# A change to a kernel

A Trainium2 kernel in Tile for eight cores. Each change is traced through the code before it is run; then its result is given, and at the end why.

## The inputs

From the reference program:

~~~python
kernel_name = 'mk_seq_preln_d1_jaxref_r4_5e5b03'
~~~

The reference program's inputs, by name, type and shape, before any split over the cores:

~~~text
L0_attn_hidden_states: bfloat16 [2, 2048, 256]
L0_attn_Wq: bfloat16 [256, 256]
L0_attn_bq: bfloat16 [256]
L0_attn_Wk: bfloat16 [256, 256]
L0_attn_bk: bfloat16 [256]
L0_attn_Wv: bfloat16 [256, 256]
L0_attn_bv: bfloat16 [256]
L0_attn_Wo: bfloat16 [768, 256]
L0_attn_bo: bfloat16 [256]
L0_attn_Wg: bfloat16 [256, 3]
L0_attn_bg: bfloat16 [3]
L0_attn_Wc: bfloat16 [1024, 256]
L0_attn_bc: bfloat16 [256]
L0_attn_Ws: bfloat16 [256, 1]
L0_attn_bs: bfloat16 [1]
L0_ffn_ln1_w: bfloat16 [256]
L0_ffn_ln2_w: bfloat16 [256]
L0_ffn_wqkv: bfloat16 [384, 256]
L0_ffn_wo: bfloat16 [256, 256]
L0_ffn_gate_w: bfloat16 [8, 256]
L0_ffn_w13: bfloat16 [8, 1024, 256]
L0_ffn_w2: bfloat16 [8, 256, 512]
~~~

## The kernel

This version passes the check below. Parts that the changes do not touch are left out, as marked.

~~~python
import numpy as np
import ml_dtypes
from concourse import mybir
import concourse.bass as bass
F32 = mybir.dt.float32
BF = mybir.dt.bfloat16
F16 = mybir.dt.float16
AF = mybir.ActivationFunctionType
AL = mybir.AluOpType
AX = mybir.AxisListType
P = 128
NEG = -1.0e30
GROUP = [list(range(8))]
def input_shard_spec():
    return {
        "L0_attn_hidden_states": ("core_a", None, None),
        "L0_ffn_w13": (("core_a", "core_b", "hbm"), None, None),
        "L0_ffn_w2": (("core_a", "core_b", "hbm"), None, None),
    }
def _constants(nc):
    f32 = np.float32
    bf16 = ml_dtypes.bfloat16
# ... lines 23 to 46 left out
    pp = np.arange(P)
# ... lines 48 to 51 left out
    c["pcol"] = np.arange(P, dtype=f32)[:, None].copy()
    return {n: nc.inline_tensor(v, name="cst_" + n) for n, v in c.items()}
def kernel(tc, ins, outs):
    nc = tc.nc
    V, S, G, T, SP = nc.vector, nc.scalar, nc.gpsimd, nc.tensor, nc.sync
# ... lines 57 to 60 left out
    x = ins["L0_attn_hidden_states"][0]
    g_in = {k[3:]: (v[:, :] if len(v.shape) == 2 else v[:] if len(v.shape) == 1 else v[:, :, :]) for k, v in ins.items()}
    from contextlib import ExitStack
    with tc.sbuf_pool(name="per", bufs=1) as per, ExitStack() as es0:
        s0 = es0.enter_context(tc.sbuf_pool(name="s0", bufs=1))
        wk = es0.enter_context(tc.sbuf_pool(name="wk", bufs=2))
        xall = s0.tile([P, 16, 256], BF, name="xall")
        for q4 in range(4):
            (SP if q4 % 2 == 0 else S).dma_start(
                out=xall[:, 4 * q4:4 * q4 + 4, :],
                in_=x[512 * q4:512 * q4 + 512, :].rearrange("(k p) d -> p k d", p=P))
        def cload(n, shape, dt, eng=SP):
            t = (per if n in ("ident_f", "ident_h", "delta", "fold") else s0).tile(shape, dt, name="c_" + n)
            eng.dma_start(out=t[:], in_=cst[n][:, :])
            return t
        def wload(n, k, m, eng=SP):
            t = s0.tile([P, k, m], BF, name="w_" + n)
            eng.dma_start(out=t[:], in_=g_in[n].rearrange("(k p) m -> p k m", p=P))
            return t
# ... lines 80 to 88 left out
        xo = s0.tile([P, 4, 256], BF, name="xo")
        xv = x.rearrange("(t c j r) d -> c j r t d", t=4, c=4, j=4, r=32)
        for c in range(4):
            SP.dma_start(out=xo[32 * c:32 * c + 32, :, :],
                         in_=xv[c, bass.ds(jj, 1), :, :, :].rearrange("o r t d -> (o r) t d"))
        par = jj // 2
        wmask = cload("wmask", [P, 256], F32)
        ones_b = cload("ones_b", [P, P], BF)
        colsb = s0.tile([P, 6, 2], BF, name="colsb")
        for n_, nm in enumerate(["attn_bq", "attn_bv", "attn_bc", "ffn_ln1_w", "ffn_ln2_w"]):
            SP.dma_start(out=colsb[:, n_, :], in_=g_in[nm].rearrange("(k p) -> p k", p=P))
        bo_b = s0.tile([P, 256], BF, name="bo_b")
        SP.dma_start(out=bo_b[:], in_=g_in["attn_bo"].partition_broadcast(P))
        bg_b = s0.tile([P, 3], BF, name="bg_b")
        SP.dma_start(out=bg_b[:], in_=g_in["attn_bg"].partition_broadcast(P))
        Wg = wload("attn_Wg", 2, 3)
        pcol = cload("pcol", [P, 1], F32)
# ... lines 106 to 109 left out
        rope = s0.tile([P, 4, 32], F32, name="rope")
        SP.dma_start(out=rope[:], in_=cst["rope"][bass.ds(jj, 1), :, :].rearrange("o p (t k) -> p (o t) k", t=4))
        delta = cload("delta", [P, P], BF)
        fold = cload("fold", [P, 64], F32)
        maskv = per.tile([P, P], BF, name="maskv")
        SP.dma_start(out=maskv[:], in_=cst["maskv"][bass.ds(jj, 1), :, :].rearrange("o p k -> p (o k)"))
        gw = s0.tile([8, 256], BF, name="gw")
        SP.dma_start(out=gw[:], in_=g_in["ffn_gate_w"])
        w13r = s0.tile([P, 8, 256], BF, name="w13r")
        SP.dma_start(out=w13r[:], in_=g_in["ffn_w13"][0].rearrange("(k p) m -> p k m", p=P))
        w2r = s0.tile([P, 2, 512], BF, name="w2r")
        SP.dma_start(out=w2r[:], in_=g_in["ffn_w2"][0].rearrange("(k p) m -> p k m", p=P))
        cols = per.tile([P, 6, 2], F32, name="cols")
        V.tensor_copy(out=cols[:, 0:5, :], in_=colsb[:, 0:5, :])
        bcc, ln1c, ln2c = [cols[:, i, :] for i in (2, 3, 4)]
        eps5 = per.tile([P, 1], F32, name="eps5")
        V.memset(eps5[:], 1e-5)
        def rsqrt(out, v, n, tag):
            I32 = mybir.dt.int32
            y0 = wk.tile([P, n], I32, name="y0_" + tag)
            V.tensor_scalar(out=y0[:], in0=v.bitcast(I32), scalar1=1, scalar2=None, op0=AL.logical_shift_right)
            V.tensor_scalar(out=y0[:], in0=y0[:], scalar1=-1.0, scalar2=1597463007.0, op0=AL.mult, op1=AL.add)
            y = y0[:].bitcast(F32)
            for it in range(3):
                q = wk.tile([P, n], F32, name="yq_" + tag)
                V.tensor_mul(out=q[:], in0=y, in1=y)
                V.scalar_tensor_tensor(out=q[:], in0=q[:], scalar=-0.5, in1=v, op0=AL.mult, op1=AL.mult)
                V.scalar_tensor_tensor(out=out if it == 2 else y, in0=q[:], scalar=1.5, in1=y,
                                       op0=AL.add, op1=AL.mult)
        def stats(src, n, tag):
            st = wk.tile([P, n, 6], F32, name="st_" + tag)
            for k in range(n):
                V.bn_stats(out=st[:, k, :], in_=src(k))
            if n == 1:
                mv = s0.tile([P, 2], F32, name="mv_" + tag)
                V.bn_aggr(out=mv[:], in_=st[:, 0, :])
                return mv[:, 0:1], mv[:, 1:2]
            mu = s0.tile([P, n], F32, name="mu_" + tag)
            var = s0.tile([P, n], F32, name="var_" + tag)
            d = wk.tile([P, n], F32, name="d_" + tag)
# ... lines 150 to 156 left out
        def rstd_of(var, n, eps, tag):
            e = wk.tile([P, n], F32, name="ve_" + tag)
            V.tensor_scalar(out=e[:], in0=var[:], scalar1=eps, scalar2=None, op0=AL.add)
            r = s0.tile([P, n], F32, name="rstd_" + tag)
            rsqrt(r[:], e[:], n, tag)
            return r
        def norm(eng, out, in_, mu, rstd, k):
            eng.tensor_scalar(out=out, in0=in_, scalar1=mu[:, k:k + 1], scalar2=rstd[:, k:k + 1],
                              op0=AL.subtract, op1=AL.mult)
        with tc.psum_pool(name="ps0", bufs=1) as ps0:
            def pf(name="pf"):
                return ps0.tile([P, 512], F32, name="pf", tag="pf", bufs=3)
            def pb():
                return ps0.tile([P, 1024], BF, name="pb", tag="pb", bufs=2)
            def ph():
                return ps0.tile([P, 1024], F16, name="ph", tag="pb", bufs=2)
            def pc():
                return ps0.tile([P, 512], F32, name="pc", tag="pc", bufs=2)
            def psel():
                return ps0.tile([P, 512], F32, name="psel", tag="psel", bufs=1)
            def wtrans(dst, src, nk, nm):
                for m in range(nm):
                    pt = pb()
                    for k in range(nk):
                        T.transpose(out=pt[:, 128 * k:128 * k + 128], in_=src[:, k, 128 * m:128 * m + 128],
                                    identity=ident_b[:])
                    S.copy(out=dst[:, m, :], in_=pt[:, 0:nk * 128])
            def hilo(dst_hi, dst_lo, src, bias=None):
                if bias is None:
                    S.copy(out=dst_hi, in_=src)
                    V.tensor_sub(out=dst_lo, in0=src, in1=dst_hi)
                else:
                    S.activation(out=dst_hi, in_=src, func=AF.Identity, bias=bias)
                    V.scalar_tensor_tensor(out=dst_lo, in0=src, scalar=bias, in1=dst_hi,
                                           op0=AL.add, op1=AL.subtract)
            WqT = s0.tile([P, 2, 256], BF, name="WqT")
            WkT = s0.tile([P, 2, 256], BF, name="WkT")
            WvT = s0.tile([P, 2, 256], BF, name="WvT")
            wtrans(WqT, Wq, 2, 2)
            wtrans(WkT, Wk, 2, 2)
            A = s0.tile([P, 2, 2, 256], F16, name="A")
# ... lines 198 to 204 left out
            cu = s0.tile([P, 2], F32, name="cu")
# ... lines 206 to 211 left out
            wsq = s0.tile([P, 2], BF, name="wsq")
# ... lines 213 to 216 left out
            nrm = s0.tile([P, 1], F32, name="nrm")
            V.tensor_scalar(out=nrm[:], in0=pt[:, 0:1], scalar1=1e-30, scalar2=None, op0=AL.add)
            lo = s0.tile([P, 1], F32, name="lo0")
            step = s0.tile([P, 1], F32, name="step0")
# ... lines 221 to 224 left out
            hT = s0.tile([P, 2, 2, 2048], F16, name="hT")
            for hf2 in range(2):
                mu, var = stats(lambda k: xall[:, 8 * hf2 + k, :], 8, f"all{hf2}")
                rstd = rstd_of(var, 8, 1e-5, f"all{hf2}")
                nmr = s0.tile([P, 8], F32, name=f"nmr{hf2}")
                V.scalar_tensor_tensor(out=nmr[:], in0=mu[:], scalar=-1.0, in1=rstd[:], op0=AL.mult, op1=AL.mult)
                for q4 in (2 * hf2, 2 * hf2 + 1):
                    pts = [pf(), pf()]
                    for kk in range(4):
                        k = 4 * q4 + kk
                        hf = wk.tile([P, 256], F32, name="hf", bufs=5)
                        if kk == 1:
                            S.activation(out=hf[:], in_=xall[:, k, :], func=AF.Identity,
                                         scale=rstd[:, k % 8:k % 8 + 1], bias=nmr[:, k % 8:k % 8 + 1])
                        else:
                            norm(G if kk == 3 else V, hf[:], xall[:, k, :], mu, rstd, k % 8)
                        for cc in range(2):
                            T.transpose(out=pts[cc][:, 128 * kk:128 * kk + 128], in_=hf[:, 128 * cc:128 * cc + 128],
# ... lines 243 to 246 left out
            TERMS = ((0, 0), (1, 0), (0, 1))
            def uproj(dst, src, n, c0, pf=pf):
                for m in range(2):
                    pt_ = pf()
                    i = 0
                    for cc in range(2):
                        for a_, b_ in TERMS:
                            T.matmul(pt_[:, 0:n], lhsT=A[:, cc, a_, 128 * m:128 * m + 128], rhs=src(cc, b_),
                                     start=(i == 0), stop=(i == 5))
                            i += 1
                    hilo(dst[:, m, 0, c0:c0 + n], dst[:, m, 1, c0:c0 + n], pt_[:, 0:n], cu[:, m:m + 1])
            def scores(dst, uT_, q0, nq, keyT):
                i = 0
                for cc in range(2):
                    for a_, b_ in TERMS:
                        T.matmul(dst, lhsT=uT_[:, cc, a_, q0:q0 + nq], rhs=keyT(cc, b_),
                                 start=(i == 0), stop=(i == 5))
                        i += 1
            def woproj(dst, oT_, q0, nq, w_):
                i = 0
                for cc in range(2):
                    for a_, b_ in TERMS:
                        T.matmul(dst, lhsT=oT_[:, cc, a_, q0:q0 + nq], rhs=B[:, w_, cc, b_, :],
                                 start=(i == 0), stop=False)
                        i += 1
                for b_ in range(2):
                    T.matmul(dst, lhsT=one_h[:, 0:nq], rhs=cbr[:, w_, b_, :], start=False, stop=(b_ == 1))
            def small_att(nq, nk, uX, keyT, ktok, oX, tag, pf=pf):
                nb = nk // 128
                s_ = pf()
                scores(s_[0:nq, 0:nk], uX, 0, nq, keyT)
                mx = wk.tile([P, 1], F32, name="a_mx" + tag)
                V.tensor_reduce(out=mx[0:nq], in_=s_[0:nq, 0:nk], axis=AX.X, op=AL.max)
                V.tensor_scalar(out=mx[0:nq], in0=mx[0:nq], scalar1=-0.25, scalar2=None, op0=AL.mult)
                pe_ = s0.tile([P, nk], F32, name="a_pe" + tag)
                sm_ = wk.tile([P, 1], F32, name="a_sum" + tag)
# ... lines 283 to 285 left out
                pbt = s0.tile([P, nk], F16, name="a_pb" + tag)
                V.tensor_scalar(out=pbt[0:nq], in0=pe_[0:nq], scalar1=sm_[0:nq], scalar2=None, op0=AL.mult)
                tp = ph()
                for kb in range(nb):
                    T.transpose(out=tp[:, kb * nq:(kb + 1) * nq], in_=pbt[0:nq, 128 * kb:128 * kb + 128],
                                identity=ident_h[0:nq, 0:nq])
                pT = s0.tile([P, nb * nq], F16, name="a_pT" + tag)
                S.copy(out=pT[:], in_=tp[:, 0:nb * nq])
                o_ = pf()
                for m in range(2):
                    for kb in range(nb):
                        T.matmul(o_[:, m * nq:(m + 1) * nq], lhsT=ktok(kb)[:, 128 * m:128 * m + 128],
                                 rhs=pT[:, kb * nq:(kb + 1) * nq], start=(kb == 0), stop=(kb == nb - 1))
                hilo(oX[:, :, 0, :], oX[:, :, 1, :], o_[:, 0:2 * nq].rearrange("p (m q) -> p m q", m=2))
            Wsb = s0.tile([P, 2, P], BF, name="Wsb")
            V.tensor_copy(out=Wsb[:], in_=Ws[:].broadcast_to([P, 2, P]))
            sbc = s0.tile([P, 2048], F32, name="sbc", tag="t20")
# ... lines 303 to 311 left out
            scol = s0.tile([P, 16], F32, name="scol")
            tmp = s0.tile([P, 16, P], F32, name="seltmp", tag="t8")
            G.tensor_mul(out=tmp[:], in0=sbc[:].rearrange("p (k q) -> p k q", k=16),
                         in1=ident_f[:].unsqueeze(1).broadcast_to([P, 16, P]))
            scr = s0.tile([P, 2048], BF, name="scr", tag="t4b")
            for it in range(4):
                thr = s0.tile([P, 1], F32, name=f"thr{it}")
                V.scalar_tensor_tensor(out=thr[:], in0=pcol[:], scalar=step[:], in1=lo[:], op0=AL.mult, op1=AL.add)
                V.tensor_scalar(out=thr[:], in0=thr[:], scalar1=-1.0, scalar2=None, op0=AL.mult)
                cnt = s0.tile([P, 1], F32, name=f"cnt{it}")
                S.activation(out=scr[:], in_=sbc[:], func=AF.Sign, bias=thr[:], accum_out=cnt[:])
                ge = s0.tile([P, 1], BF, name=f"ge{it}")
# ... lines 324 to 326 left out
                nn = s0.tile([P, 1], F32, name=f"nn{it}")
                V.tensor_scalar(out=nn[:], in0=pt[:, 0:1], scalar1=-1.0, scalar2=None, op0=AL.add)
                lo2 = s0.tile([P, 1], F32, name=f"lo{it + 1}")
                V.scalar_tensor_tensor(out=lo2[:], in0=nn[:], scalar=step[:], in1=lo[:], op0=AL.mult, op1=AL.add)
                step2 = s0.tile([P, 1], F32, name=f"step{it + 1}")
# ... lines 332 to 334 left out
            B = s0.tile([P, 3, 2, 2, 256], F16, name="B")
            cbr = s0.tile([1, 3, 2, 256], F16, name="cbr")
# ... lines 337 to 349 left out
            one_h = s0.tile([1, P], F16, name="one_h")
            V.memset(one_h[:], 1.0)
            off = (par + jj % 2) * 32
            uT = s0.tile([P, 2, 2, 512], F16, name="uT", tag="t4a")
            uproj(uT, lambda cc, hl: hT[:, cc, hl, bass.ds(off, 1024)].rearrange("p (i u) -> p i u", u=64)[:, :, 0:32],
                  512, 0)
            wS = s0.tile([P, 4, 256], F32, name="wS")
            wmx = s0.tile([P, 4], F32, name="wmx")
            for t2 in range(2):
# ... lines 359 to 362 left out
                V.tensor_add(out=wS[:, 2 * t2:2 * t2 + 2, :], in0=pt[:].rearrange("p (a b) -> p a b", a=2),
                             in1=wmask[:].unsqueeze(1).broadcast_to([P, 2, 256]))
                V.tensor_reduce(out=wmx[:, 2 * t2:2 * t2 + 2], in_=wS[:, 2 * t2:2 * t2 + 2, :], axis=AX.X, op=AL.max)
            V.tensor_scalar(out=wmx[:], in0=wmx[:], scalar1=-0.25, scalar2=None, op0=AL.mult)
            hw = s0.tile([P, 8, 256], F16, name="hw")
# ... lines 368 to 374 left out
            wsum = s0.tile([P, 4], F32, name="wsum")
            wP = s0.tile([P, 4, 256], F16, name="wP")
# ... lines 377 to 383 left out
            wPT = s0.tile([P, 4, 2, P], F16, name="wPT")
            pt = ph()
            for t in range(4):
                for kb in range(2):
                    T.transpose(out=pt[:, 256 * t + 128 * kb:256 * t + 128 * kb + 128],
                                in_=wP[:, t, 128 * kb:128 * kb + 128], identity=ident_h[:])
            S.copy(out=wPT[:].rearrange("p a b c -> p (a b c)"), in_=pt[:])
            oT = s0.tile([P, 2, 2, 512], F16, name="oT")
            for m in range(2):
                pt = pf()
                for t in range(4):
                    for kb in range(2):
                        T.matmul(pt[:, 128 * t:128 * t + 128], lhsT=hw[:, 2 * t + kb, 128 * m:128 * m + 128],
                                 rhs=wPT[:, t, kb, :], start=(kb == 0), stop=(kb == 1))
                hilo(oT[:, m, 0, :], oT[:, m, 1, :], pt[:])
            wqkvT = s0.tile([P, 2, 384], BF, name="wqkvT")
            wtrans(wqkvT, wqkv, 3, 2)
            woT = per.tile([P, 2, 256], BF, name="woT")
            wtrans(woT, wof, 2, 2)
            wmine = per.tile([P, 3072], BF, name="wmine")
            wtrans(wmine[:, 0:2048].rearrange("p (m f) -> p m f", m=2), w13r, 8, 2)
            wtrans(wmine[:, 2048:3072].rearrange("p (m f) -> p m f", m=4), w2r, 2, 4)
            gwT = per.tile([P, 2, 8], BF, name="gwT")
# ... lines 407 to 413 left out
            pre = s0.tile([P, 4, 256], F32, name="pre")
# ... lines 415 to 417 left out
            hoT = s0.tile([P, 2, 2, 512], F16, name="hoT")
# ... lines 419 to 423 left out
            gz = s0.tile([P, 4, 3], F32, name="gz")
# ... lines 425 to 434 left out
            gt = s0.tile([P, 4, 3], F32, name="gt")
            S.activation(out=gt[:], in_=gz[:], func=AF.Tanh, scale=0.5)
            V.tensor_scalar(out=gt[:], in0=gt[:], scalar1=0.5, scalar2=0.5, op0=AL.mult, op1=AL.add)
            gs = s0.tile([P, 4], F32, name="gs")
# ... lines 439 to 442 left out
            cT = s0.tile([P, 2, 2, 512], F16, name="cT")
            for m in range(2):
                pt = pc()
                n = 0
                for s in range(4):
# ... lines 448 to 453 left out
            uC = s0.tile([P, 2, 2, P], F16, name="uC")
            uproj(uC, lambda cc, hl: cT[:, cc, hl, :].rearrange("p (i u) -> p i u", u=128)[:, :, bass.ds(jj * 32, 32)],
                  128, 0, pc)
            ctok = s0.tile([P, 4, 256], F16, name="ctok")
            pt = ph()
# ... lines 459 to 463 left out
            oC = s0.tile([P, 2, 2, P], F16, name="oC")
            small_att(128, 512, uC, lambda cc, hl: cT[:, cc, hl, :], lambda kb: ctok[:, kb, :], oC, "c", pc)
            V.tensor_reduce(out=scol[:], in_=tmp[:], axis=AX.X, op=AL.add)
            msk = s0.tile([P, 16], BF, name="msk")
            V.tensor_scalar(out=msk[:], in0=scol[:], scalar1=lo[:], scalar2=None, op0=AL.is_gt)
            cum = s0.tile([P, 16], BF, name="cum0")
            V.memset(cum[:], 0.0)
            V.tensor_copy(out=cum[:, 1:16], in_=msk[:, 0:15])
            for sh in (1, 2, 4, 8):
                nx = s0.tile([P, 16], BF, name=f"cum{sh}")
# ... lines 474 to 479 left out
            pos = s0.tile([P, 16], F32, name="pos")
# ... lines 481 to 483 left out
            for k in range(16):
                oh = wk.tile([P, P], BF, name="oh", bufs=3)
                V.tensor_scalar(out=oh[:], in0=iota[:], scalar1=pos[:, k:k + 1], scalar2=None, op0=AL.is_equal)
                T.matmul(pt[:, 0:256], lhsT=oh[:], rhs=xall[:, k, :], start=(k == 0), stop=(k == 15))
            xs = s0.tile([P, 256], F32, name="xs")
# ... lines 489 to 491 left out
            hs = s0.tile([P, 256], F32, name="hs")
            norm(V, hs[:], xs[:], mus, rstds, 0)
            stok = s0.tile([P, 2, 256], F16, name="stok")
            S.copy(out=stok[:, 0, :], in_=hs[:])
            V.tensor_sub(out=stok[:, 1, :], in0=hs[:], in1=stok[:, 0, :])
            sT = s0.tile([P, 2, 2, P], F16, name="sT")
# ... lines 498 to 503 left out
            uS = s0.tile([P, 2, 2, 32], F16, name="uS")
            oS = s0.tile([P, 2, 2, 32], F16, name="oS")
            uproj(uS, lambda cc, hl: sT[:, cc, hl, bass.ds(jj * 32, 32)], 32, 0, psel)
            small_att(32, 128, uS, lambda cc, hl: sT[:, cc, hl, :], lambda kb: stok[:, 0, :], oS, "s", psel)
            x1 = per.tile([P, 4, 256], F32, name="x1")
            xf = per.tile([P, 4, 256], F32, name="xf")
            h2T = s0.tile([P, 2, 2, 512], F16, name="h2T", tag="t4a")
            mine = s0.tile([P, 1280], F16, name="mine")
            every = s0.tile([P, 8, 1280], F16, name="every", tag="t20")
            qaug = s0.tile([P, 4, 4, 4, 64], F16, name="qaug", tag="t8")
            kaug = s0.tile([P, 4, 4, 64], F16, name="kaug")
            vtok = s0.tile([P, 2, 2, 64], F16, name="vtok")
            qr = s0.tile([P, 4, 256], F32, name="qr", tag="t4b")
# ... lines 517 to 520 left out
            eps46 = s0.tile([P, 1], F32, name="eps46")
            V.memset(eps46[:], 4e-6)
            eps10 = s0.tile([P, 1], F32, name="eps10")
            V.memset(eps10[:], 1e-10)
            def rstd_act(var, scale, eps, tag):
                r = s0.tile([P, 1], F32, name="rsa_" + tag)
                S.activation(out=r[:], in_=var[:], func=AF.Sqrt, scale=scale, bias=eps[:, 0:1])
                V.reciprocal(out=r[:], in_=r[:])
                return r
            pf_ = pf
            def finish_rows(grp):
                n = len(grp)
                pf = pc if n == 1 else pf_
                t0_ = grp[0]
                gsl = slice(t0_, t0_ + n)
                tg = f"g{t0_}"
                if t0_ == 0:
# ... lines 538 to 547 left out
                    V.scalar_tensor_tensor(out=pre[0:32, 0, :], in0=pt[0:32, 0:256], scalar=gt[0:32, 0, 1:2],
                                           in1=pre[0:32, 0, :], op0=AL.mult, op1=AL.add)
                else:
                    for t in (1, 2, 3):
                        pt = pf()
# ... lines 553 to 555 left out
                mu1, var1 = stats(lambda k: pre[:, t0_ + k, :], n, "o1" + tg)
                rs1 = rstd_of(var1, n, 4e-6, "o1" + tg) if n > 1 else rstd_act(var1, 1.0, eps46, "o1" + tg)
                for k in range(n):
                    t = t0_ + k
# ... lines 560 to 562 left out
                ve = wk.tile([P, n], F32, name="vv" + tg)
                V.tensor_scalar(out=ve[:], in0=var2[:], scalar1=1.0 + 1e-5, scalar2=1e-10, op0=AL.mult, op1=AL.add)
                rs3 = s0.tile([P, n], F32, name="rs3" + tg)
                if n > 1:
                    rsqrt(rs3[:], ve[:], n, "rs3" + tg)
                else:
                    rs3 = rstd_act(var2, 1.0 + 1e-5, eps10, "rs3" + tg)
                rs2 = rstd_of(var2, n, 1e-5, "x1" + tg)
# ... lines 571 to 573 left out
                sh = s0.tile([P, n], F32, name="sh" + tg)
# ... lines 575 to 580 left out
                for k in range(n):
                    t = t0_ + k
                    hn = wk.tile([P, 256], F32, name="hn" + tg, bufs=n)
# ... lines 584 to 593 left out
                for t in grp:
# ... lines 595 to 601 left out
                    def rb(a, b, nh):
                        return rope[:, t, a:b].unsqueeze(1).broadcast_to([P, nh, b - a])
                    kv = pt[:, 256:320].rearrange("p (h d) -> p h d", d=16)
                    k1 = wk.tile([P, 4, 16], F32, name="k1" + tg, bufs=n)
                    k2 = wk.tile([P, 4, 16], F32, name="k2" + tg, bufs=n)
# ... lines 607 to 617 left out
            pt = ph()
            for pp in range(2):
                for t in range(4):
                    T.transpose(out=pt[:, 512 * pp + 128 * t:512 * pp + 128 * t + 128],
                                in_=kaug[:, t, 2 * pp:2 * pp + 2, :].rearrange("p a b -> p (a b)"),
                                identity=ident_h[:])
            V.tensor_copy(out=mine[:, 0:512], in_=pt[:, 0:512])
            S.copy(out=mine[:, 512:1024], in_=pt[:, 512:1024])
            pt = ph()
            for tt in range(2):
                T.transpose(out=pt[:, 128 * tt:128 * tt + 128], in_=vtok[:, tt, :, :].rearrange("p a b -> p (a b)"),
                            identity=ident_h[:])
            V.tensor_copy(out=mine[:, 1024:1280], in_=pt[:, 0:256])
            with tc.collective(replica_groups=GROUP, shared_outs=[every[:]], sems=1) as cc_:
                (recv,) = cc_.sems
                cc_.remote_dma_broadcast_einops(every[:], mine[:], remote_sem=recv, repeat="R p f -> S p R f")
                cc_.wait_inc(recv, 16, acquire=[every[:]])
            QT = per.tile([P, 2, 2048], F16, name="QT")
            for t in (1, 3, 2, 0):
                r1 = wk.tile([P, 16, 16], F32, name="r1")
                r2 = wk.tile([P, 16, 16], F32, name="r2")
                pv_ = qr[:, t, :].rearrange("p (h d) -> p h d", d=16)
                def rb(a, b):
                    return rope[:, t, a:b].unsqueeze(1).broadcast_to([P, 16, b - a])
                V.tensor_mul(out=r1[:], in0=pv_, in1=rb(0, 16))
                V.tensor_mul(out=r2[:, :, 0:8], in0=pv_[:, :, 8:16], in1=rb(16, 24))
                V.tensor_mul(out=r2[:, :, 8:16], in0=pv_[:, :, 0:8], in1=rb(24, 32))
                V.tensor_add(out=r1[:], in0=r1[:], in1=r2[:])
                qv = r1[:].rearrange("p (g h) d -> p h g d", g=4)
                S.copy(out=qaug[:, t, :, :, 0:16], in_=qv)
                V.tensor_sub(out=qaug[:, t, :, :, 16:32], in0=qv, in1=qaug[:, t, :, :, 0:16])
                S.copy(out=qaug[:, t, :, :, 33:49], in_=qv)
                for pp in range(2):
                    pt = ph()
                    for h in range(4):
                        T.transpose(out=pt[:, 128 * h:128 * h + 128],
                                    in_=qaug[:, t, h, 2 * pp:2 * pp + 2, :].rearrange("p a b -> p (a b)"),
                                    identity=ident_h[:])
                    S.copy(out=QT[:, pp, 512 * t:512 * t + 512].rearrange("p (c h r) -> p h c r", c=4, h=4),
                           in_=pt[:, 0:512].rearrange("p (h c r) -> p h c r", h=4, c=4))
            KT = per.tile([P, 2, 2048], F16, name="KT")
            VT = per.tile([P, 1024], F16, name="VT")
            ev = every[:, bass.ds(bb * 4, 4), :]
            for pp in range(2):
                V.tensor_copy(out=KT[:, pp, :].rearrange("p (i j r) -> p j i r", j=4, r=32),
                              in_=ev[:, :, 512 * pp:512 * pp + 512].rearrange("p j (i r) -> p j i r", r=32))
            V.tensor_copy(out=VT[:].rearrange("p (i j r) -> p j i r", j=4, r=32),
                          in_=ev[:, :, 1024:1280].rearrange("p j (i r) -> p j i r", r=32))
            va = per.tile([P, 16, 4, 32], F16, name="va")
            G.memset(va[:], 0.0)
            G.memset(va[:, :, :, 16:17], 1.0)
            pt = pf()
            for k in range(16):
                T.matmul(pt[:], lhsT=ident_h[:], rhs=QT[:, k % 2, 512:1024], start=True, stop=True)
        es0.close()
        es1 = es0
        per1 = es1.enter_context(tc.sbuf_pool(name="per1", bufs=1, reuse_waits="tile"))
        wk = es1.enter_context(tc.sbuf_pool(name="wk1", bufs=2, reuse_waits="tile"))
        wall = per1.tile([P, 8, 3072], BF, name="wall")
        with tc.collective(replica_groups=GROUP, shared_outs=[wall[:]], sems=1) as cc_:
            (recv2,) = cc_.sems
            cc_.remote_dma_broadcast_einops(wall[:], wmine[:], remote_sem=recv2, repeat="R p f -> S p R f")
            cc_.wait_inc(recv2, 16, acquire=[wall[:]])
        atf = per1.tile([P, 4, 256], F32, name="atf")
        with tc.psum_pool(name="ps1", bufs=1, reuse_waits="tile") as ps1:
            mxs, nms, pos, pes, osbs = {}, {}, {}, {}, {}
            def bank(n="pm"):
                return ps1.tile([P, 512], F32, name=n, tag="pm", bufs=3)
            def m_unit(t, pp, c, pc, u):
                if (t, pp) not in mxs:
                    mxs[t, pp] = wk.tile([P, 2, 4, 4], F32, name="m_mx", bufs=4)
                    V.memset(mxs[t, pp][:], NEG)
                mx = mxs[t, pp]
                i = 4 * t + c
                nb = 4 if pc < t else c + 1
                last = pc == t
                nf = 128 * (nb - 1) if last else 512
                pm = bank()
                hb = 64 * u
                lhs = QT[hb:hb + 64, pp, 128 * i:128 * i + 128]
                wn = (96 if (t, pp) == items[0] else 0) * nb
                if wn:
                    T.matmul(pm[:, 0:wn], lhsT=QT[:, pp, 128 * i:128 * i + 128], rhs=KT[:, pp, 0:wn],
                             start=True, stop=True)
                if nf:
                    T.matmul(pm[:, 0:nf], lhsT=lhs, rhs=KT[hb:hb + 64, pp, 512 * pc:512 * pc + nf],
                             start=True, stop=True)
                if last:
                    T.matmul(pm[:, nf:nf + 128], lhsT=lhs,
                             rhs=KT[hb:hb + 64, pp, 512 * pc + nf:512 * pc + nf + 128], start=True, stop=False)
                    T.matmul(pm[:, nf:nf + 128], lhsT=delta[hb:hb + 64, :],
                             rhs=maskv[hb:hb + 64, :], start=False, stop=True)
                V.tensor_reduce(out=mx[:, u, c, pc:pc + 1], in_=pm[:, 0:128 * nb], axis=AX.X, op=AL.max)
            nmz = [per1.tile([P, 4, P], F16, name=f"nmz{k}") for k in range(2)]
            for k in range(2):
                G.memset(nmz[k][:], 0.0)
            def m_done(t, pp):
                nms[t, pp] = nm = nmz[len(nms) % 2]
                V.tensor_reduce(out=nm[:, :, 32::64].rearrange("p c u -> p u c"), in_=mxs[t, pp][:], axis=AX.X,
                                op=AL.max, negate=True)
            def m_row(t, pp):
                nm = nms[t, pp]
                pr = ps1.tile([P, 512], F32, name="pr", bufs=1)
                qs = QT[:, pp, 512 * t:512 * t + 512]
                T.matmul(pr[:], lhsT=ident_h[:], rhs=qs, start=True, stop=False, skip_group_check=True)
                for c in range(4):
                    T.matmul(pr[:, 128 * c:128 * c + 128], lhsT=nm[:, c, :], rhs=ident_h[:],
                             start=False, stop=True, skip_group_check=True)
                S.copy(out=qs, in_=pr[:])
            def st_unit(t, pp, kb, u):
                c0 = max(0, kb - 4 * t)
                d = kb >= 4 * t
                n = 512 - 128 * c0
                z = 128 if d else 0
                q0 = 512 * t + 128 * c0
                st = ps1.tile([P, 512], F32, name="st", bufs=3)
                hb = 64 * u
                kl = KT[hb:hb + 64, pp, 128 * kb:128 * kb + 128]
                if n > z:
                    T.matmul(st[:, z:n], lhsT=kl, rhs=QT[hb:hb + 64, pp, q0 + z:512 * t + 512], start=True, stop=True)
                if d:
                    T.matmul(st[:, 0:128], lhsT=kl, rhs=QT[hb:hb + 64, pp, q0:q0 + 128], start=True, stop=False)
                    T.matmul(st[:, 0:128], lhsT=maskv[hb:hb + 64, :], rhs=delta[hb:hb + 64, :],
                             start=False, stop=True)
                pe_ = wk.tile([P, 512], F16, name="pexp", bufs=10)
                pad = 128 if (kb == 1 and t == 0) else 0
                if pad:
                    G.memset(pe_[:, 0:128], 0.0)
                S.activation(out=pe_[:, pad:pad + n], in_=st[:, 0:n], func=AF.Exp)
                pes[t, pp, kb, u] = (pe_, c0 if not pad else 0, n + pad)
            def vtok_unit(i):
                pt = ps1.tile([P, 1024], F16, name="pr", bufs=1)
                for k in range(2):
                    T.transpose(out=pt[:, 128 * k:128 * k + 128], in_=VT[:, 128 * (i + k):128 * (i + k) + 128],
                                identity=ident_h[:])
                for k in range(2):
                    for u in range(2):
                        V.tensor_copy(out=va[:, i + k + 8 * u, :, 0:16],
                                      in_=pt[:, 128 * k + 64 * u:128 * k + 64 * u + 64].rearrange(
                                          "p (g d) -> p g d", g=4))
            def pv(t, pp, kb2):
                if kb2 == 0:
                    pos[t, pp] = ps1.tile([P, 512], F32, name="po", bufs=1)
                po = pos[t, pp]
                for par_ in range(2):
                    for u in range(2):
                        kb = kb2 + par_
                        pe_, c0, n = pes.pop((t, pp, kb, u))
                        g = 2 * par_ + u
                        T.matmul(po[32 * g:32 * g + 32, 128 * c0:512], lhsT=va[:, kb, 2 * pp + u, :],
                                 rhs=pe_[:, 0:n], start=(kb < 2), stop=(kb >= 4 * t + 2),
                                 tile_position=(0, 32 * g), skip_group_check=True)
            def finish(t, pp):
                po = pos[t, pp]
                osbs[t, pp] = osb = wk.tile([P, 512], F32, name="osb")
                S.copy(out=osb[:].rearrange("p (h c r) -> p c h r", c=4, h=4),
                       in_=po[:].rearrange("p (c h r) -> p c h r", c=4, h=4))
            def post(t, pp):
                osb = osbs[t, pp]
                ptr = ps1.tile([P, 512], F32, name="pr", bufs=1)[:, 0:256].rearrange("p (h g d) -> p h g d", h=4, g=2)
                for h in range(4):
                    T.matmul(ptr[:, h, :, :].rearrange("p a b -> p (a b)"),
                             lhsT=osb[:, 128 * h:128 * h + 128], rhs=fold[:], start=True, stop=True)
                rc = wk.tile([P, 4, 2], F32, name="rc")
                V.reciprocal(out=rc[:], in_=ptr[:, :, :, 16])
                V.tensor_mul(out=atf[:, t, 128 * pp:128 * pp + 128].rearrange("p (g h d) -> p h g d", g=2, h=4),
                             in0=ptr[:, :, :, 0:16], in1=rc[:].unsqueeze(3).broadcast_to([P, 4, 2, 16]))
            x2 = per1.tile([P, 4, 256], F32, name="x2")
            acc = per1.tile([P, 4, 256], F32, name="acc")
            wts = per1.tile([P, 4, 8], F32, name="wts")
            h3Ts = {}
            def rows_post(h, tiles, bk):
                sfx = f"_{h}"
                n = len(tiles)
                aT = per1.tile([P, 2, 2, 128 * n], F16, name="aT" + sfx)
                ms = per1.tile([P, n], F32, name="ms" + sfx)
                rs = per1.tile([P, n], F32, name="rs" + sfx)
                h3T = per1.tile([P, 2, 2, 128 * n], F16, name="h3T" + sfx)
                h3Ts[h] = h3T
                def step1():
                    pt = bk()
                    for cc in range(2):
                        for k, t in enumerate(tiles):
                            o = 128 * (n * cc + k)
                            T.transpose(out=pt[:, o:o + 128], in_=atf[:, t, 128 * cc:128 * cc + 128],
                                        identity=ident_f[:])
                    pv_ = pt[:, 0:256 * n].rearrange("p (a b) -> p a b", a=2)
                    S.copy(out=aT[:, :, 0, :], in_=pv_)
                    V.tensor_sub(out=aT[:, :, 1, :], in0=pv_, in1=aT[:, :, 0, :])
                def step2():
                    pt = bk()
                    for k, t in enumerate(tiles):
                        i = 0
                        for cc in range(2):
# ... lines 812 to 815 left out
                    for k, t in enumerate(tiles):
                        V.tensor_add(out=x2[:, t, :], in0=pt[:, 256 * k:256 * k + 256], in1=xf[:, t, :])
                        sq = wk.tile([P, 256], F32, name="sq" + sfx)
# ... lines 819 to 822 left out
                def step3():
                    pt = bk()
                    for k, t in enumerate(tiles):
                        hn = wk.tile([P, 256], F32, name="hn" + sfx)
# ... lines 827 to 835 left out
                def step4():
                    pt = bk()
                    for k, t in enumerate(tiles):
                        i = 0
                        for cc in range(2):
# ... lines 841 to 844 left out
                    lg = wk.tile([P, n, 8], F32, name="lg" + sfx)
                    V.tensor_copy(out=lg[:], in_=pt[:, 0:8 * n].rearrange("p (a b) -> p a b", a=n))
                    for k, t in enumerate(tiles):
                        m8 = wk.tile([P, 8], F32, name="m8" + sfx)
                        V.max(out=m8[:], in_=lg[:, k, :])
                        nm1 = wk.tile([P, 1], F32, name="nm1" + sfx)
                        V.tensor_scalar(out=nm1[:], in0=m8[:, 0:1], scalar1=-1.0, scalar2=None, op0=AL.mult)
                        ex = wk.tile([P, 8], F32, name="ex" + sfx)
                        S.activation(out=ex[:], in_=lg[:, k, :], func=AF.Exp, bias=nm1[:])
                        sm = wk.tile([P, 1], F32, name="smw" + sfx)
# ... lines 855 to 857 left out
                        V.tensor_scalar(out=wts[:, t, :], in0=ex[:], scalar1=sm[:],
                                        scalar2=0.5 if h == "a" else 1.0, op0=AL.mult, op1=AL.mult)
                return [(0.0, step1), (2.0, step2), (6.0, step3), (2.5, step4)]
            def experts(h, tiles, bk):
                n = 128 * len(tiles)
                nf = 256 // n
                gTs = {}
                def up(e, f0):
                    if f0 == 0:
                        gTs[e] = wk.tile([P, 4, n], BF, name=f"gT_{h}")
                    h3T, gT = h3Ts[h], gTs[e]
                    pab = bk()[:].rearrange("p (f w q) -> p f w q", f=nf, w=2)
                    for f in range(nf):
                        for w_ in range(2):
                            for cc in range(2):
                                o = 1024 * cc + 512 * w_ + 128 * (f0 + f)
                                T.matmul(pab[:, f, w_, :], lhsT=wall[:, e, o:o + 128],
                                         rhs=h3T[:, cc, 0, :], start=(cc == 0), stop=(cc == 1))
                    sl = wk.tile([P, nf, n], F32, name=f"sl_{h}", bufs=3)
                    if h != "a":
                        S.activation(out=sl[:], in_=pab[:, :, 0, :], func=AF.Silu)
                        V.tensor_mul(out=gT[:, f0:f0 + nf, :], in0=pab[:, :, 1, :], in1=sl[:])
                        return
                    S.activation(out=sl[:], in_=pab[:, :, 0, :], func=AF.Tanh, scale=0.5)
                    g1 = wk.tile([P, nf, n], F32, name=f"g1_{h}", bufs=3)
                    V.scalar_tensor_tensor(out=g1[:], in0=sl[:], scalar=1.0, in1=pab[:, :, 0, :],
                                           op0=AL.add, op1=AL.mult)
                    if f0 == 3:
                        g3 = wk.tile([P, nf, n], F32, name=f"g3_{h}", bufs=2)
                        S.copy(out=g3[:], in_=pab[:, :, 1, :])
                        G.tensor_mul(out=gT[:, f0:f0 + nf, :], in0=g3[:], in1=g1[:])
                    else:
                        V.tensor_mul(out=gT[:, f0:f0 + nf, :], in0=pab[:, :, 1, :], in1=g1[:])
                def down(e):
                    gT = gTs[e]
                    py = bk()
                    for k, t in enumerate(tiles):
                        for f in range(4):
                            T.matmul(py[:, 256 * k:256 * k + 256], lhsT=gT[:, f, 128 * k:128 * k + 128],
                                     rhs=wall[:, e, 2048 + 256 * f:2048 + 256 * f + 256],
                                     start=(f == 0), stop=(f == 3))
                    for k, t in enumerate(tiles):
                        V.scalar_tensor_tensor(out=acc[:, t, :], in0=py[:, 256 * k:256 * k + 256],
                                               scalar=wts[:, t, e:e + 1], in1=acc[:, t, :], op0=AL.mult, op1=AL.add)
                st = []
                for e in range(8):
                    for f0 in range(0, 4, nf):
                        st.append(lambda e=e, f0=f0: up(e, f0))
                        if e and f0 == (2 if nf == 1 else 0):
                            st.append(lambda e=e: down(e - 1))
                st.append(lambda: down(7))
                return st
            def send(h, tiles, queues):
                n = len(tiles)
                res = per1.tile([P, n, 256], BF, name=f"res_{h}")
                for k, t in enumerate(tiles):
                    S.copy(out=res[:, k, :], in_=acc[:, t, :])
                rall = per1.tile([P, 8, 256 * n], BF, name=f"rall_{h}")
                with tc.collective(replica_groups=GROUP, shared_outs=[rall[:]], sems=1) as cc_:
                    (recv3,) = cc_.sems
                    cc_.remote_dma_broadcast_einops(rall[:], res[:].rearrange("p a b -> p (a b)"), remote_sem=recv3,
                                                    repeat="R p f -> S p R f")
                    cc_.wait_inc(recv3, 16, acquire=[rall[:]])
                t0_ = tiles[0]
                for b_ in range(2):
                    for c in range(4):
                        ov = outs[0][b_].rearrange("(t c j r) d -> c r j t d", t=4, c=4, j=4, r=32)
                        for k, t in enumerate(tiles):
                            queues[(c + k) % len(queues)].dma_start(
                                out=ov[c, :, :, t, :],
                                in_=rall[32 * c:32 * c + 32, 4 * b_:4 * b_ + 4, 256 * k:256 * k + 256])
            bkn = [0]
            def bk_pr():
                return ps1.tile([P, 512], F32, name="moe", tag="pr", bufs=1)
            def bk_pm():
                return bank("posta")
            def bk_po():
                return ps1.tile([P, 512], F32, name="postc", tag="po", bufs=1)
            def bk_both():
                bkn[0] += 1
                return bank("moeb") if bkn[0] % 2 else ps1.tile([P, 512], F32, name="moec", tag="st", bufs=3)
            items = [(1, 0), (3, 0), (3, 1), (2, 0), (2, 1), (1, 1), (0, 0), (0, 1)]
            T0, slow = 1e9, 1.9
            ev_, tm, ts = [], 0.0, 0.0
            def put(at, f, *a_):
                ev_.append((at, len(ev_), f, a_))
            for i in range(0, 8, 2):
                put(1.0 + i, vtok_unit, i)
            def mdur(t):
                return sum(2 * (0.066 + 0.00104 * 128 * (4 if pc < t else c + 1)) for c in range(4) for pc in range(t + 1))
            def sdur(t):
                return sum(2 * (0.1 + 0.000834 * (512 - 128 * max(0, kb - 4 * t))) for kb in range(4 * t + 4))
            for k_, (t, pp) in enumerate(items):
                for c in range(4):
                    for pc in range(t + 1):
                        for u in range(2):
                            put(tm, m_unit, t, pp, c, pc, u)
                            tm += (0.066 + 0.00104 * 128 * (4 if pc < t else c + 1)) * (slow if tm > T0 else 1.0)
                put(tm, m_done, t, pp)
                put(tm + 1.2, m_row, t, pp)
                ts = max(ts, tm + 3.0)
                pace = 1.0
                if k_ + 1 < len(items):
                    pace = max(1.0, (tm + mdur(items[k_ + 1][0]) - 1.0 - ts) / sdur(t))
                for kb in range(4 * t + 4):
                    for u in (1, 0):
                        put(ts, st_unit, t, pp, kb, u)
                        ts += (0.1 + 0.000834 * (512 - 128 * max(0, kb - 4 * t))) * pace * (slow if ts > T0 else 1.0)
                    if kb % 2 == 1:
                        put(ts + 0.95, pv, t, pp, kb - 1)
                put(ts + 1.5, finish, t, pp)
                put(ts + 3.5, post, t, pp)
                ts += 0.5
                if (t, pp) == (2, 1):
                    at = ts + 6.0
                    for dt, f in rows_post("a", (2, 3), bk_pr):
                        at += dt
                        put(at, f)
                    T0 = at = at + 3.0
                    for f in experts("a", (2, 3), bk_both):
                        put(at, f)
                        at += 1.1
                if (t, pp) == (0, 1):
                    at = ts + 6.0
                    for dt, f in rows_post("c", (0,), bk_pr):
                        at += dt
                        put(at, f)
            order = sorted(ev_, key=lambda e: e[:2])
            cut = max(k for k, e in enumerate(order) if e[2] is post) + 1
            with tc.manual_schedule(engines={mybir.EngineType.PE}):
                for _, _, f, a in order[:cut]:
                    f(*a)
            for _, f in rows_post("b", (1,), bk_po):
                f()
            for _, _, f, a in order[cut:]:
                f(*a)
            send("a", (2, 3), (SP,))
            for f in experts("c", (0,), bk_both):
                f()
            send("c", (0,), (SP,))
            for f in experts("b", (1,), bk_both):
                f()
            send("b", (1,), (SP, S))
~~~

## The check

Each version is built for the chip and then run in the instruction-level simulator with its race detector on. The run must end, and the outputs must be finite and agree with the reference within bounds. A version can fail by a data race, a semaphore race, a deadlock, NaN or inf, wrong values, a read of memory that it has not written, or a refusal by the build. The simulator fills memory that was never written with NaN and refuses most reads of bytes that still belong to an earlier tile. Tile gives a tile its slot at its first write; tiles of one tag take their slots in the order in which the code first writes them, while other ready work may be reordered; a deadlock over slots is found when the kernel is built. The race detector takes semaphore waits and drains, with what follows from them, as order. Queue order serves between TensorE's matmuls and transposes, except in the row-tile case below; on another engine it does not order a compute instruction's write after an earlier compute instruction's read, whatever the distance. It also counts as data races, when nothing orders them, two engines on one PSUM bank and 32-partition quadrant, reads included; two matmuls from different row tiles of one tiling mode into one bank and quadrant; and two Pool instructions in which different Q7 cores both read or both write the same 16 partitions, the cores being counted from each operand's start partition. A wait on an engine's compute instruction covers its earlier compute instructions. Most reads of SBUF or PSUM bytes last written under another tensor's name are refused, padding included.

## Change 1, to the kernel above

~~~diff
--- before.py
+++ after.py
@@ -695,7 +695,7 @@
                 pm = bank()
                 hb = 64 * u
                 lhs = QT[hb:hb + 64, pp, 128 * i:128 * i + 128]
-                wn = (96 if (t, pp) == items[0] else 0) * nb
+                wn = warm[t, pp] * nb
                 if wn:
                     T.matmul(pm[:, 0:wn], lhsT=QT[:, pp, 128 * i:128 * i + 128], rhs=KT[:, pp, 0:wn],
                              start=True, stop=True)
@@ -936,8 +936,8 @@
             def bk_both():
                 bkn[0] += 1
                 return bank("moeb") if bkn[0] % 2 else ps1.tile([P, 512], F32, name="moec", tag="st", bufs=3)
-            items = [(1, 0), (3, 0), (3, 1), (2, 0), (2, 1), (1, 1), (0, 0), (0, 1)]
-            T0, slow = 1e9, 1.9
+            items = [(1, 0), (1, 1), (3, 0), (3, 1), (2, 0), (2, 1), (0, 0), (0, 1)]
+            warm = dict(zip(items, (96, 72, 32, 16, 0, 0, 0, 0)))
             ev_, tm, ts = [], 0.0, 0.0
             def put(at, f, *a_):
                 ev_.append((at, len(ev_), f, a_))
@@ -952,7 +952,7 @@
                     for pc in range(t + 1):
                         for u in range(2):
                             put(tm, m_unit, t, pp, c, pc, u)
-                            tm += (0.066 + 0.00104 * 128 * (4 if pc < t else c + 1)) * (slow if tm > T0 else 1.0)
+                            tm += (0.066 + 0.00104 * 128 * (4 if pc < t else c + 1))
                 put(tm, m_done, t, pp)
                 put(tm + 1.2, m_row, t, pp)
                 ts = max(ts, tm + 3.0)
@@ -962,39 +962,35 @@
                 for kb in range(4 * t + 4):
                     for u in (1, 0):
                         put(ts, st_unit, t, pp, kb, u)
-                        ts += (0.1 + 0.000834 * (512 - 128 * max(0, kb - 4 * t))) * pace * (slow if ts > T0 else 1.0)
+                        ts += (0.1 + 0.000834 * (512 - 128 * max(0, kb - 4 * t))) * pace
                     if kb % 2 == 1:
                         put(ts + 0.95, pv, t, pp, kb - 1)
                 put(ts + 1.5, finish, t, pp)
                 put(ts + 3.5, post, t, pp)
                 ts += 0.5
-                if (t, pp) == (2, 1):
-                    at = ts + 6.0
-                    for dt, f in rows_post("a", (2, 3), bk_pr):
-                        at += dt
-                        put(at, f)
-                    T0 = at = at + 3.0
-                    for f in experts("a", (2, 3), bk_both):
-                        put(at, f)
-                        at += 1.1
-                if (t, pp) == (0, 1):
-                    at = ts + 6.0
-                    for dt, f in rows_post("c", (0,), bk_pr):
-                        at += dt
-                        put(at, f)
+                for grp_, tiles_, last_, bk_ in (("a", (1, 3), (3, 1), bk_pr), ("b", (2,), (2, 1), bk_pr),
+                                                 ("c", (0,), (0, 1), bk_po)):
+                    if (t, pp) == last_:
+                        at = ts + 6.0
+                        for dt, f in rows_post(grp_, tiles_, bk_):
+                            at += dt
+                            put(at, f)
+            end_ = ts
+            at = tm - 4.0
+            for f in experts("a", (1, 3), bk_both):
+                put(at, f)
+                at += 1.0
             order = sorted(ev_, key=lambda e: e[:2])
-            cut = max(k for k, e in enumerate(order) if e[2] is post) + 1
+            cut = max(k for k, e in enumerate(order) if e[2] is post or e[0] <= end_ + 18.0) + 1
             with tc.manual_schedule(engines={mybir.EngineType.PE}):
                 for _, _, f, a in order[:cut]:
                     f(*a)
-            for _, f in rows_post("b", (1,), bk_po):
-                f()
             for _, _, f, a in order[cut:]:
                 f(*a)
-            send("a", (2, 3), (SP,))
+            send("a", (1, 3), (SP,))
+            for f in experts("b", (2,), bk_both):
+                f()
+            send("b", (2,), (SP,))
             for f in experts("c", (0,), bk_both):
                 f()
-            send("c", (0,), (SP,))
-            for f in experts("b", (1,), bk_both):
-                f()
-            send("b", (1,), (SP, S))
+            send("c", (0,), (SP, S))
~~~

### Trace

Step 1. The diff, hunk by hunk.
- Hunk 1: `wn = warm[t, pp] * nb` sets the width of the extra matmul into `pm` (tag "pm", 3 bufs). It reads `QT` and `KT`.
- Hunk 2: `items` is reordered to (1,0),(1,1),(3,0),(3,1),(2,0),(2,1),(0,0),(0,1). `warm` appears, `T0` and `slow` go.
- Hunk 3: the `slow` factor leaves the `tm` advance.
- Hunk 4: the same for `ts`. The row groups become a=(1,3), b=(2,), c=(0,), with banks from "pr", "pr" and "po". The experts of a are put from `tm - 4.0`, one per 1.0. `end_` and a new `cut` are added, and the separate b rows go. The sends are reordered.

Step 2. Warm matmuls. Is the width legal, and does the extra data survive? The widest is 96*4 = 384 columns, below 512. For (1,0), c=0, pc=1: nb=1, nf=0, wn=96; then `start=True` on columns 0:128 overwrites. For (3,0), pc=0: nb=4, wn=128, nf=512 overwrites all. For (3,1), c=3, pc=3: wn=64, nf=384, and 384:512 comes from the last pair. The `tensor_reduce` reads 128*nb columns, all written by `start=True` matmuls; the Trainium skill (PSUM page) states that the first-matmul flag overwrites the output. `warm` has a key for each item and is bound before the first `m_unit` call. `QT[:, pp, ...]` is changed only by the item's own `m_row`, which comes after its `m_unit`s. Closed.

Step 3. The clock `tm`. Per item, `mdur(t)` is 4t terms of 2*(0.066+0.53248)=1.197 plus a diagonal of 3.190: t=0: 3.190, t=1: 7.978, t=2: 12.766, t=3: 17.554. Running sums: 7.978, 15.956, 33.510, 51.064, 63.830, 76.597, 79.787, 82.977. The last value is 82.977.

Step 4. The clock `ts`. `sdur(t)` is 4t*1.054 + 2.935: 2.935, 7.151, 11.367, 15.583.
- (1,0): start 10.978, pace 1, end 18.129, then 18.629.
- (1,1): start 18.956, pace (33.510-1-18.956)/7.151 = 1.895, end 32.510, then 33.010.
- (3,0): start 36.510, pace 1, end 52.093, then 52.593.
- (3,1): start 54.064, pace 1, end 69.647, post at 73.147, then 70.147.
- (2,0): start 70.147, end 81.514, then 82.014.
- (2,1): end 93.381, then 93.881.
- (0,0): end 96.816, then 97.316. (0,1): end 100.251, `end_` = 100.751.

Step 5. Single-slot "po". Does a `pv` with kb2=0 precede the former item's `finish`? (1,0) finishes at 19.629; (1,1) first calls `pv` at 18.956+2*1.997+0.95 = 23.90. (3,1) finishes at 71.147; (2,0) calls `pv` at 73.205. (2,1) finishes at 94.881; (0,0) calls it at 96.726. (0,0) finishes at 98.316; (0,1) calls it at 100.161. Group c on "po" starts at 100.751+6 = 106.751, after `finish` of (0,1) at 101.751. The order of uses is clean.

Step 6. The `nmz` pair: `nmz[len(nms) % 2]` alternates. The `m_row` of (0,0) stands at 80.987 and the `m_done` of (0,1) at 82.977, on the other buffer. The next reuse of any buffer follows its `m_row`: (2,1)'s at 77.797 precedes (0,1)'s `m_done`. Closed.

Step 7. The rows of group a. `(t, pp) == last_` holds at (3,1): at = 70.147+6.0 = 76.147. With `[(0.0, step1), (2.0, step2), (6.0, step3), (2.5, step4)]` the times are step1 76.147, step2 78.147, step3 84.147, step4 86.647. The posts of tiles 1 and 3, the last at 73.147, precede step1, so `atf` is ready.

Step 8. The experts of group a. `at = tm - 4.0` gives 78.977, with `at += 1.0`. Question: does anything put them after step3 and step4? `order = sorted(ev_, key=lambda e: e[:2])` sorts on time alone, then on insertion index. In the old text `T0 = at = at + 3.0` counted on from step4, so the order was built in; the new line takes its start from `tm`, which has no tie to group a's rows. Up calls for e=0 stand at 78.977, 79.977, 80.977, 81.977; e=1 f0 and f1 at 82.977 and 83.977. Six `up` calls come before step3 at 84.147.

Step 9. What do those calls read? `rhs=h3T[:, cc, 0, :]` with `h3T = h3Ts[h]`. The dictionary entry exists, since `rows_post` fills it when the list is made, so Python does not stop. The bytes are another matter. The printed part of step1 writes `aT`, that of step2 writes `x2`, and that of step3 makes `hn`. The lines that fill `h3T` are left out; the printed order places the normalised rows `hn` in step3, so no earlier write of `h3T` is visible or plausible, since it is the normalised input that the experts use. The first `up` at 78.977 therefore reads `h3T_a` with no writer ahead of it in program order.

Step 10. Can Tile move the write ahead? Dependencies are taken from the access history in the order traced, so a later write becomes a write after this read, never its producer. `manual_schedule` on PE also holds the matmuls in this order. The bytes of `per1` lie where closed pools were or were never written; either way the read is of unwritten or foreign data.

Step 11. The same for `wts`. `down(0)` is the eighth entry, at 85.977, and reads `wts[:, t, e:e + 1]`; step4, which writes it, stands at 86.647. That is a second read before the write, on VectorE. The writer of `acc` is left out.

Step 12. Remaining places. The experts of a end at 78.977+39 = 117.977. Group c's step4 is at 106.751+10.5 = 117.251. `cut` takes all up to 118.751, so both are inside the manual part. Groups b and c run their experts after the cut, with rows done. The 0.5 factors follow the name "a" in step4 and in `up`, which stays consistent. Tiles 0 to 3 are each sent once.

Step 13. Weighing. The reads of `h3T` ahead of its first write are fixed by the computed times and hold on every schedule; the `wts` read comes later. The forecast is a refused read of memory not yet written, with a build refusal or NaN as weaker forms of the same fault.

Verdict before the run: it reads memory that it has not written, or goes out of bounds (chance of passing: 4 in 100).

### Result

The version read memory that it had not written, or went out of bounds.

~~~text
concourse.bass_interp.WorkerFailure: Worker process crashed during simulation: 1 (exit code 1), 2 (exit code 1), 3 (exit code 1), 4 (exit code 1), 5 (exit code 1), 6 (exit code 1), 7 (exit code 1)
Worker 1 raised RuntimeError: Attempt to read data for sbuf tensor h3T_a_1518 (id: 285) accessed memory that's potentially conflicting with
- every_1065 (line 512, id: 203)
(The other workers' errors are in this exception's `raised`, and on stderr.)
~~~

## Trying a fix

Steps 8 and 9 found this: `h3T_a_1518` is the `h3T` of group a, which `up` reads from 78.977, and its bytes were still those of `every_1065`. `at = tm - 4.0` set it off. The expert start has to be tied to step4 of those rows, which also orders `wts`.

~~~diff
--- before.py
+++ after.py
@@ -976,6 +976,8 @@
                             at += dt
                             put(at, f)
+                        if grp_ == "a":
+                            ready_ = at
             end_ = ts
-            at = tm - 4.0
+            at = max(tm - 4.0, ready_ + 3.0)
             for f in experts("a", (1, 3), bk_both):
                 put(at, f)
~~~

Group a's step4 stands at 86.647, so its experts start at 89.647, behind the likely writes of `h3T` and `wts`. The 40 entries now end at 128.647; those past 118.751 fall behind the cut, still before `send`. Banks from "pm" and "st" are taken and read within one call, so no slot cycle is expected. The remaining risk is a race or a slot deadlock that the early read hid. Chance of passing: 88 in 100.

The patched version passed the check.

The run confirms that starting group a's experts after its step4 removes the refused read; the patched version was not run on a chip. It is a cure, with 3.0 to spare. It gives up the early start, 89.647 instead of 78.977, so ten expert entries now fall outside the manual schedule. That step3 holds the writes of `h3T` rests on left-out lines, as "likely" says; step4's write of `wts` is printed. The experts of b and c already follow their rows.

## Why change 1 failed

The rule is Tile's: it takes dependencies from the accesses in the order in which they are traced, so a reader emitted before its writer gets no dependency on it. In the passing kernel `T0 = at = at + 3.0` counted on from step4. A chip would be harmed too (not run): the code holds PE to this order, so the matmuls would multiply stale bytes.

The trace in hindsight. Step 8 decided it, on the times of steps 3, 4 and 7; recounted, 78.977, 84.147 and 86.647 all hold. Step 9 rested on left-out lines for the writer of `h3T`, and said so; the message supports it. The result settles step 10's open choice between foreign and unwritten bytes: they were foreign. Step 11's second fault, `down(0)` at 85.977 reading `wts` before step4 at 86.647, follows by the same arithmetic if step4's printed write is the first, but no run showed it alone. In the patched version the experts start at 89.647 and `down(0)` stands at 96.647.

To carry over. When work is sorted into an emission order by estimated times, recompute the times after each reordering and check that every consumer is emitted after the step that writes what it reads. Deriving its start from that step's time builds this in; a start taken from another clock has to be checked against it.
